# A change to a kernel

A Trainium2 kernel in Tile for eight cores. Each change is traced through the code before it is run; then its result is given, and at the end why.

## The inputs

From the reference program:

~~~python
kernel_name = 'mk_decoder_preln_d1_seqx_r8_758483'
~~~

The reference program's inputs, by name, type and shape, before any split over the cores:

~~~text
x: bfloat16 [16, 56, 128]
ctx_768: bfloat16 [16, 1500, 96]
L0_attn_W_qkv: bfloat16 [128, 384]
L0_attn_b_qkv: bfloat16 [384]
L0_attn_W_out: bfloat16 [128, 128]
L0_attn_b_out: bfloat16 [128]
L0_xattn_Wq: bfloat16 [128, 1024]
L0_xattn_Wkv: bfloat16 [96, 2048]
L0_xattn_Wproj: bfloat16 [1024, 128]
L0_xattn_bproj: bfloat16 [128]
L0_ffn_gate_w: bfloat16 [8, 128]
L0_ffn_ln_gamma: bfloat16 [128]
L0_ffn_ln_beta: bfloat16 [128]
L0_ffn_fc1s: bfloat16 [8, 512, 128]
L0_ffn_b1s: bfloat16 [8, 512]
L0_ffn_fc2s: bfloat16 [8, 128, 512]
L0_ffn_b2s: bfloat16 [8, 128]
~~~

## The kernel

This version passes the check below.

~~~python
import numpy as np
import ml_dtypes
import concourse.bass as bass
from concourse import mybir
F32 = mybir.dt.float32
BF = mybir.dt.bfloat16
FH = mybir.dt.float16
ALU = mybir.AluOpType
ACTF = mybir.ActivationFunctionType
AX = mybir.AxisListType
ENG = mybir.EngineType
EPS = 1e-5
ALL = [list(range(8))]
TIE = 2.0 ** -37
LO, HI = 1e-25, 1e18
def input_shard_spec():
    m = ("core_a", "core_b", "hbm")
    return {
        "x": (m, None, None),
        "ctx_768": (m, None, None),
        "L0_xattn_Wq": (None, m),
        "L0_xattn_Wproj": (m, None),
        "L0_ffn_fc1s": (m, None, None),
        "L0_ffn_fc2s": (m, None, None),
        "L0_ffn_b1s": (m, None),
    }
def _consts():
    p = np.arange(128)
    c = np.zeros((128, 16), np.float32)
    for j in range(4):
        c[:, j] = ((p // 8) % 4 == j)
    c[:, 4] = p < 127
    c[:, 5] = p == 127
    c[:, 6] = p % 64 < 56
    q = p % 64
    for e in range(8):
        c[:, 8 + e] = ((q < 24) & (q % 8 == e)) * 1.0 - ((q >= 32) & (q < 56) & ((q - 32) % 8 == e)) + ((q >= 56) & (q < 60))
    t = np.arange(896)
    idx = np.stack([-(t // 128) * 128 * TIE, -(t % 128) * TIE]).astype(ml_dtypes.bfloat16)
    own = np.zeros((8, 128, 128), np.float32)
    for r in range(8):
        i = 112 * r + np.where(p < 64, np.minimum(p, 55), 56 + np.minimum(p - 64, 55))
        for h in (0, 64):
            own[r, h:h + 24], own[r, h + 56:h + 58] = 1, 1
            own[r, h + 58], own[r, h + 59] = (i // 128) * 128 * TIE, (i % 128) * TIE
    own = own.astype(ml_dtypes.bfloat16)
    eo = np.zeros((128, 2, 56), np.float16)
    for b in range(2):
        for s in range(56):
            eo[64 * b + s, s % 2, 28 * b + s // 2] = 1
    return c, idx, own, eo
def kernel(tc, ins, outs):
    nc = tc.nc
    V, S, G, T, SY = nc.vector, nc.scalar, nc.gpsimd, nc.tensor, nc.sync
    out = outs[0]
    ins = {k: v[tuple(slice(None) for _ in v.shape)] for k, v in ins.items()}
    cnp, inp, onp, enp = _consts()
    ctab = nc.inline_tensor(cnp, name="ctab")
    itab = nc.inline_tensor(inp, name="itab")
    otab = nc.inline_tensor(onp, name="otab")
    etab = nc.inline_tensor(enp.reshape(128, 112), name="etab")
    with tc.sbuf_pool(name="sb", bufs=1) as sb, tc.psum_pool(name="ps", bufs=1) as ps, \
            tc.manual_schedule(engines={ENG.PE, ENG.DVE, ENG.Activation, ENG.SP, ENG.Pool}):
        def t(shape, dt, name, tag=None, bufs=None):
            return sb.tile(shape, dt, name=name, tag=tag or name, bufs=bufs or 1)
        def psS(name, shape=(128, 2, 512), dt=F32):
            return ps.tile(list(shape), dt, name=name, tag="S", bufs=2)
        def psO(i, name, shape=(128, 512), dt=F32):
            return ps.tile(list(shape), dt, name=name, tag=f"O{i}", bufs=1)
        def psM(shape, dt, name):
            return ps.tile(shape, dt, name=name, tag="M", bufs=2)
        def gather(dst, src):
            with tc.collective(replica_groups=ALL, shared_outs=[dst], sems=1) as cc:
                (rv,) = cc.sems
                cc.remote_dma_broadcast_einops(dst, src, remote_sem=rv, repeat="R p f -> S p R f")
                cc.wait_inc(rv, 16, acquire=[dst])
        xs = t([128, 128], BF, "xs")
        xflat = ins["x"].rearrange("b s d -> (b s) d")
        V.memset(xs[96:128, :], 0.0)
        wz = t([128, 512], BF, "wz")
        V.memset(wz[:], 0.0)
        def warm(dst, n, cols=512):
            for _ in range(n):
                T.matmul(dst[:, 0:cols], lhsT=wz[:, 0:128], rhs=wz[:, 0:cols], start=True, stop=True)
        SY.dma_start(xs[0:64, :], xflat[0:64])
        S.dma_start(xs[64:120, :], xflat[56:112])
        cst = t([128, 16], F32, "cst")
        SY.dma_start(cst[:], ctab[:, :])
        wqkv = t([128, 384], BF, "wqkv")
        S.dma_start(wqkv[:], ins["L0_attn_W_qkv"][:, :])
        wq2 = t([128, 128], BF, "wq2")
        SY.dma_start(wq2[:], ins["L0_xattn_Wq"][:, :])
        wp2 = t([128, 128], BF, "wp2")
        SY.dma_start(wp2[:], ins["L0_xattn_Wproj"][:, :])
        S.preload_act_table(ACTF.Exp)
        ident = t([128, 128], BF, "ident")
        V.memset(ident[:], 1.0)
        rows = t([3, 128], BF, "rows")
        rowp = t([1, 256], BF, "rowp")
        G.affine_select(out=ident[:], in_=ident[:], pattern=[[-1, 128]], compare_op=ALU.is_equal, fill=0.0, base=0, channel_multiplier=1)
        G.dma_start(rows[:], ins["L0_attn_b_qkv"].rearrange("(a b) -> a b", a=3))
        y1 = [t([125, 12, 97], BF, f"y{b}") for b in range(2)]
        G.memset(y1[0][:, :, 96:97], 1.0)
        G.memset(y1[1][:, :, 96:97], 1.0)
        P1 = t([128, 904], BF, "P1")
        G.memset(P1[:, 896:904], 1.0)
        pid = G.partition_id()
        identf = t([128, 128], F32, "identf")
        G.tensor_copy(identf[:], ident[:])
        identh = t([128, 128], FH, "identh")
        mhalf = t([128, 1], F32, "mhalf")
        V.memset(mhalf[:], -0.5)
        onesf = t([128, 128], BF, "onesf")
        G.memset(onesf[:], 1.0)
        ones1 = t([1, 128], BF, "ones1")
        V.memset(ones1[:], 1.0)
        v9 = t([128, 16, 9], FH, "v9")
        V.memset(v9[:], 0.0)
        V.memset(v9[0:56, :, 8:9], 1.0)
        V.memset(v9[64:120, :, 8:9], 1.0)
        oT = t([96, 16, 2, 64], FH, "oT")
        V.memset(oT[:, :, :, 56:64], 0.0)
        V.tensor_copy(identh[:], ident[:])
        wout = t([128, 128], BF, "wout")
        ysrc = [ins["ctx_768"][b].rearrange("(p t) c -> p t c", t=12) for b in range(2)]
        SY.dma_start(y1[0][0:112, :, 0:96], ysrc[0][0:112])
        SY.dma_start(y1[0][112:125, :, 0:96], ysrc[0][112:125])
        SY.dma_start(wout[:], ins["L0_attn_W_out"][:, :])
        f1 = t([128, 4, 128], BF, "f1")
        SY.dma_start(f1[:], ins["L0_ffn_fc1s"][0].rearrange("(c p) d -> p c d", p=128))
        f2 = t([128, 512], BF, "f2")
        SY.dma_start(f2[:], ins["L0_ffn_fc2s"][0])
        g8 = t([8, 128], BF, "g8")
        SY.dma_start(g8[:], ins["L0_ffn_gate_w"][:, :])
        rows2 = t([2, 128], BF, "rows2")
        SY.dma_start(rows2[0:1, :], ins["L0_ffn_ln_gamma"].unsqueeze(0))
        SY.dma_start(rows2[1:2, :], ins["L0_ffn_ln_beta"].unsqueeze(0))
        SY.dma_start(y1[1][0:112, :, 0:96], ysrc[1][0:112])
        SY.dma_start(y1[1][112:125, :, 0:96], ysrc[1][112:125])
        b1r = t([128, 512], BF, "b1r")
        SY.dma_start(b1r[:], ins["L0_ffn_b1s"][0].partition_broadcast(128))
        wk2 = t([96, 128], BF, "wk2")
        wv2 = t([96, 128], BF, "wv2")
        G.dma_start(wk2[:], ins["L0_xattn_Wkv"][:, bass.ds(pid * 128, 128)])
        def norm(src, tag, mid=None):
            st = t([128, 6], F32, tag + "st")
            mv = t([128, 2], F32, tag + "mv")
            ve = t([128, 1], F32, tag + "ve")
            rs = t([128, 1], F32, tag + "rs")
            V.bn_stats(st[:], src)
            V.bn_aggr(mv[:], st[:])
            V.tensor_scalar(ve[:], mv[:, 1:2], EPS, None, op0=ALU.add)
            G.tensor_tensor(rs[:], ve[:], mhalf[:], ALU.pow)
            if mid is not None:
                mid()
            xn = t([128, 128], FH, tag + "xn")
            V.tensor_scalar(xn[:], src, mv[:, 0:1], rs[:], op0=ALU.subtract, op1=ALU.mult)
            return xn
        xn = norm(xs[:], "l1")
        G.dma_start(wv2[:], ins["L0_xattn_Wkv"][:, bass.ds(pid * 128 + 1024, 128)])
        G.dma_start(rowp[:, 0:128], ins["L0_attn_b_out"].unsqueeze(0))
        G.dma_start(rowp[:, 128:256], ins["L0_xattn_bproj"].unsqueeze(0))
        w0 = psS("w0")[:, 0, :]
        warm(w0, 8)
        warm(w0, 1, 256)
        pr = psS("pr", (128, 3), BF)
        T.transpose(pr[:], rows[:], ident[0:3, 0:3])
        cols = t([128, 5], F32, "cols")
        S.copy(cols[:, 0:3], pr[:])
        cq = t([128, 1], F32, "cq")
        S.activation(cq[:], cols[:, 0:1], ACTF.Copy, scale=cst[:, 3:4])
        pt = psM([128, 128], FH, "pt1")
        T.transpose(pt[:], xn[:], identh[:])
        xnT = t([128, 128], FH, "xnT")
        V.tensor_copy(xnT[:], pt[:])
        warm(w0, 1, 256)
        pq_ = psM([128, 128], F32, "pq_")
        T.matmul(pq_[:], lhsT=wqkv[:, 0:128], rhs=xnT[:], start=True, stop=True)
        pk_ = psO(0, "pk_", (128, 128))
        T.matmul(pk_[:], lhsT=wqkv[:, 128:256], rhs=xnT[:], start=True, stop=True)
        pq2 = psO(1, "pq2", (128, 128))
        T.matmul(pq2[:], lhsT=wqkv[:, 0:128], rhs=xnT[:], start=True, stop=True)
        pv = psM([128, 128], F32, "pv")
        T.matmul(pv[:], lhsT=xnT[:], rhs=wqkv[:, 256:384], start=True, stop=True)
        qm = t([128, 3, 128], FH, "qm")
        qm3 = t([128, 128], FH, "qm3")
        kT = t([128, 128], FH, "kT")
        V.scalar_tensor_tensor(out=qm[:], in0=pq_[:].unsqueeze(1).to_broadcast([128, 3, 128]), scalar=cols[:, 0:1],
                               in1=cst[:, 0:3].unsqueeze(2).to_broadcast([128, 3, 128]), op0=ALU.add, op1=ALU.mult)
        S.activation(kT[:], pk_[:], ACTF.Identity, bias=cols[:, 1:2])
        S.activation(qm3[:], pq2[:], ACTF.Identity, scale=cst[:, 3:4], bias=cq[:])
        V.tensor_scalar(v9[:, :, 0:8], pv[:].rearrange("p (h d) -> p h d", d=8), cst[:, 6:7], None, op0=ALU.mult)
        warm(w0, 3)
        for half in range(2):
            s1 = psS(f"s1{half}")
            for g2 in range(2):
                g = half * 2 + g2
                gr = slice(32 * g, 32 * g + 32)
                for b in range(2):
                    T.matmul(s1[64 * b:64 * b + 64, g2, 0:168].rearrange("p (j q) -> p j q", j=3),
                             lhsT=kT[gr, 64 * b:64 * b + 64], rhs=qm[gr, :, 64 * b:64 * b + 56], start=True, stop=True)
                    T.matmul(s1[64 * b:64 * b + 64, g2, 168:224],
                             lhsT=kT[gr, 64 * b:64 * b + 64], rhs=qm3[gr, 64 * b:64 * b + 56], start=True, stop=True)
            S.activation(P1[:, half * 448:half * 448 + 448].rearrange("p (g c) -> p g c", g=2), s1[:, :, 0:224], ACTF.Exp)
        w1 = psO(1, "w1")
        warm(w1, 3)
        o1 = psM([128, 16, 9], F32, "o1")
        for h in range(16):
            for b in range(2):
                T.matmul(o1[64 * b:64 * b + 64, h, :], lhsT=P1[64 * b:64 * b + 64, h * 56:h * 56 + 64],
                         rhs=v9[64 * b:64 * b + 64, h, :], start=True, stop=True)
        gm = t([8, 1], F32, "gm")
        gc = t([8, 128], F32, "gc")
        gT = t([128, 8], F32, "gT")
        py0 = psS("py0", (96, 2, 8, 128), BF)
        def y0t(lo, hi):
            for k in range(lo, hi):
                T.transpose(py0[:, k // 6, k % 6, 0:125], y1[0][:, k, 0:96], ident[0:125, 0:125])
        pw = psM([128, 320], BF, "pw")
        T.transpose(pw[:, 0:128], wq2[:], ident[:])
        T.transpose(pw[:, 128:224], wk2[:], ident[0:96, 0:96])
        T.transpose(pw[:, 224:320], wv2[:], ident[0:96, 0:96])
        wT = t([128, 320], BF, "wT")
        S.copy(wT[:], pw[:])
        y0t(0, 4)
        warm(w1, 1)
        rcall = t([128, 30], F32, "rcall")
        rc1 = rcall[:, 0:16]
        V.reciprocal(rc1, o1[:, :, 8])
        on1 = t([128, 16, 8], FH, "on1")
        V.tensor_tensor(on1[:], o1[:, :, 0:8], rc1.unsqueeze(2).to_broadcast([128, 16, 8]), ALU.mult)
        pam = [psO(i, f"pam{i}") for i in range(2)]
        aw = t([128, 2, 96], FH, "aw")
        mw = t([96, 2, 128], FH, "mw")
        for i in range(2):
            r = slice(64 * i, 64 * i + 64)
            T.matmul(pam[i][:, 0:96], lhsT=wT[r, 0:128], rhs=wT[r, 128:224], start=True, stop=True)
            S.copy(aw[:, i, :], pam[i][:, 0:96])
        awa = t([128, 8, 192], FH, "awa")
        mwa = t([96, 8, 256], FH, "mwa")
        gather(awa[:], aw[:].rearrange("p a c -> p (a c)"))
        V.reduce_sum(gm[:], g8[:], axis=AX.X)
        V.tensor_scalar(gc[:], g8[:], 128.0, gm[:], op0=ALU.mult, op1=ALU.subtract)
        pa = psM([128, 128], FH, "pa")
        T.transpose(pa[:], on1[:].rearrange("p h d -> p (h d)"), identh[:])
        aT = t([128, 128], FH, "aT")
        V.tensor_scalar(aT[:], pa[:], cols[:, 2:3], float(1.0 / np.sqrt(128.0)), op0=ALU.add, op1=ALU.mult)
        y0t(4, 8)
        po = psM([128, 128], F32, "po")
        T.matmul(po[:], lhsT=ones1[:], rhs=rowp[:, 0:128], start=True, stop=False)
        T.matmul(po[:], lhsT=aT[:], rhs=wout[:], start=False, stop=True)
        x1 = t([128, 128], F32, "x1")
        V.tensor_tensor(x1[:], po[:], xs[:], ALU.add)
        y0t(8, 12)
        pgx = psM([128, 512], F32, "pgx")
        pgc = pgx[:, 0:8]
        T.transpose(pgc, gc[:], identf[0:8, 0:8])
        S.mul(gT[:], pgc, 1.0 / 128.0)
        for i in range(2):
            r = slice(64 * i, 64 * i + 64)
            T.matmul(pam[i][0:96, 128:256], lhsT=wT[r, 224:320], rhs=wp2[r, :], start=True, stop=True)
        yT = [t([97, 12, 128], BF, f"yT{b}") for b in range(2)]
        for i in range(2):
            S.copy(mw[:, i, :], pam[i][0:96, 128:256])
        S.copy(yT[0][0:96, :, 0:125].rearrange("p (a k) c -> p a k c", a=2), py0[:, :, 0:6, 0:125])
        C1 = t([128, 128], FH, "C1")
        G.affine_select(out=C1[:], in_=ident[:], pattern=[[0, 128]], compare_op=ALU.not_equal, fill=-1.0, base=-127, channel_multiplier=1)
        warm(pgx[:, 128:512], 1, 384)
        def mid():
            py = psO(0, "py10", (96, 6, 128), BF)
            for k in range(6):
                T.transpose(py[:, k, 0:125], y1[1][:, k, 0:96], ident[0:125, 0:125])
            V.tensor_copy(yT[1][0:96, 0:6, 0:125], py[:, :, 0:125])
        xn2 = norm(x1[:], "l2", mid)
        gather(mwa[:], mw[:].rearrange("p a c -> p (a c)"))
        pr2 = psM([128, 2], BF, "pr2")
        T.transpose(pr2[:], rows2[:], ident[0:2, 0:2])
        S.copy(cols[:, 3:5], pr2[:])
        LW = t([128, 128], FH, "LW")
        fT = t([128, 1024], FH, "fT")
        fraw = t([128, 512], BF, "fraw")
        fw = t([128, 8, 1024], FH, "fw")
        pf = psS("pf", (128, 2, 1024), BF)
        for c in range(4):
            T.transpose(pf[:, 0, 128 * c:128 * c + 128], f1[:, c, :], ident[:])
        for c in range(4):
            T.transpose(pf[:, 1, 128 * c:128 * c + 128], f2[:, 128 * c:128 * c + 128], ident[:])
        S.copy(fraw[:], pf[:, 0, 0:512])
        py11 = psO(1, "py11", (96, 6, 128), BF)
        for k in range(6):
            T.transpose(py11[:, k, 0:125], y1[1][:, 6 + k, 0:96], ident[0:125, 0:125])
        S.copy(yT[1][0:96, 6:12, 0:125], py11[:, :, 0:125])
        warm(pgx[:, 128:512], 1, 256)
        pt2 = psM([128, 128], FH, "pt2")
        T.transpose(pt2[:], xn2[:], identh[:])
        xn2T = t([128, 128], FH, "xn2T")
        V.tensor_copy(xn2T[:], pt2[:])
        qT = [[t([96, 448], FH, f"qT{b}{i}") for i in range(2)] for b in range(2)]
        def queries(b, i, eng):
            pq = psM([96, 448], F32, f"pq{b}{i}") if b == 0 else psO(i, f"pq{b}{i}", (96, 448))
            for k in range(8):
                h = 8 * i + k
                T.matmul(pq[:, k * 56:k * 56 + 56], lhsT=awa[:, h // 2, 96 * (h % 2):96 * (h % 2) + 96],
                         rhs=xn2T[:, 64 * b:64 * b + 56], start=True, stop=True)
            (eng.copy if eng is S else eng.tensor_copy)(qT[b][i][:], pq[:])
        queries(0, 0, V)
        queries(0, 1, S)
        V.tensor_copy(fT[:, 512:1024], pf[:, 1, 0:512])
        b2r = t([128, 1024], BF, "b2r")
        G.memset(b2r[:], 0.0)
        SY.dma_start(b2r[0:1, :], ins["L0_ffn_b2s"].rearrange("e d -> (e d)").unsqueeze(0))
        EO = t([128, 112], FH, "EO")
        SY.dma_start(EO[:], etab[:, :])
        spa = t([128, 8, 112], BF, "spa")
        G.memset(spa[:], 1.0)
        for h in (0, 64):
            SY.dma_start(spa[h + 56:h + 58].rearrange("p r f -> p (r f)"), itab[:, :])
        own = t([128, 128], BF, "own")
        G.dma_start(own[:], otab[bass.ds(pid, 1)].rearrange("r p f -> (r p) f"))
        sel = [t([128, 128], BF, f"sel{e}") for e in range(8)]
        EF = t([128, 112], F32, "EF")
        G.tensor_copy(EF[:], EO[:])
        hs = [t([128, 4, 2, 64], FH, f"hs{i}") for i in range(4)]
        for i in range(4):
            G.memset(hs[i][:, :, :, 56:64], 0.0)
        def side(i):
            if i in (0, 1):
                queries(1, i, V)
            if i == 2:
                V.tensor_scalar(LW[:], C1[:], cols[:, 3:4], None, op0=ALU.mult)
                V.tensor_copy(LW[:, 127:128], cols[:, 4:5])
            if i == 5:
                pf3 = psM([128, 512], F32, "pf3")
                T.matmul(pf3[:], lhsT=LW[:], rhs=fraw[:], start=True, stop=True)
                V.scalar_tensor_tensor(out=fT[:, 0:512], in0=b1r[:], scalar=cst[:, 5:6], in1=pf3[:], op0=ALU.mult, op1=ALU.add)
                gather(fw[:], fT[:])
        on1b = t([128, 3, 96], FH, "on1b")
        on = [t([128, 7, 96], FH, f"on{b}") for b in range(2)]
        rc = [[rcall[:, 16 + 7 * b + 4 * i:20 + 7 * b + 3 * i] for i in range(2)] for b in range(2)]
        oo = {}
        Ps = {}
        def smm(b, k):
            s2 = psS(f"s2{b}_{k}")
            for i in range(2):
                T.matmul(s2[0:125, i, 0:448], lhsT=yT[b][0:96, k, 0:125], rhs=qT[b][i][:], start=True, stop=True)
            P = t([125, 896], BF, f"P{b}_{k}", tag="P", bufs=5)
            S.activation(P[:].rearrange("p (a c) -> p a c", a=2), s2[0:125, :, 0:448], ACTF.Exp, scale=0.125)
            Ps[b, k] = P
        def pvmm(b, k):
            if k == 0:
                oo[b] = [psO(i, f"oo{b}{i}") if b == 0 else psM([128, 512], F32, f"oo{b}{i}") for i in range(2)]
            P = Ps.pop((b, k))
            for j in range(7):
                bank, col = (0, j) if j < 4 else (1, j - 4)
                T.matmul(oo[b][bank][:, col * 97:col * 97 + 97], lhsT=P[:, 128 * j:128 * j + 128], rhs=y1[b][:, k, :],
                         start=(k == 0 and j in (0, 4)), stop=(k == 11), skip_group_check=True)
        def normalize(b):
            for i, lo, n in ((0, 0, 4), (1, 4, 3)):
                o3 = oo[b][i][:, 0:97 * n].rearrange("p (j c) -> p j c", c=97)
                V.reciprocal(rc[b][i], o3[:, :, 96])
                V.tensor_tensor(on[b][:, lo:lo + n, :], o3[:, :, 0:96], rc[b][i].unsqueeze(2).to_broadcast([128, n, 96]), ALU.mult)
        pend = []
        for i in range(24):
            b, k = divmod(i, 12)
            smm(b, k)
            pend.append((b, k))
            lag = 2
            while len(pend) > lag:
                pvmm(*pend.pop(0))
                if pend[0] == (1, 0):
                    normalize(0)
            side(i)
            if i == 16:
                tc.mark_branch_hint_location("guard", hint=0, engines=[ENG.PE])
        pot0 = psO(0, "pot0", (96, 896), FH)
        for j in range(7):
            T.transpose(pot0[:, 128 * j:128 * j + 128], on[0][:, j, :], identh[:])
        V.tensor_copy(oT[:, :, 0, 0:56], pot0[:].rearrange("p (h s) -> p h s", s=56))
        for bk in pend:
            pvmm(*bk)
        w2 = psS("w2")[:, 0, :]
        warm(w2, 1)
        o3 = [oo[1][i][:, 0:97 * n].rearrange("p (j c) -> p j c", c=97) for i, n in ((0, 4), (1, 3))]
        for i in range(2):
            V.reciprocal(rc[1][i], o3[i][:, :, 96])
        for j in range(3):
            S.activation(on1b[:, j, :], o3[1][:, j, 0:96], ACTF.Copy, scale=rc[1][1][:, j:j + 1])
        V.tensor_tensor(on[1][:, 0:4, :], o3[0][:, :, 0:96], rc[1][0].unsqueeze(2).to_broadcast([128, 4, 96]), ALU.mult)
        ck = t([128, 30], F32, "ck")
        cnt = t([128, 1], F32, "cnt")
        flag = t([1, 1], mybir.dt.int32, "flag")
        V.tensor_scalar(ck[:], rcall[:], LO, HI, op0=ALU.max, op1=ALU.min)
        V.scalar_tensor_tensor(out=ck[:], in0=ck[:], scalar=1.0, in1=rcall[:], op0=ALU.mult, op1=ALU.is_equal, accum_out=cnt[:])
        pota = psO(1, "pota", (96, 512), FH)
        for j in range(4):
            T.transpose(pota[:, 128 * j:128 * j + 128], on[1][:, j, :], identh[:])
        V.tensor_copy(oT[:, 0:9, 1, 0:56], pota[:, 0:504].rearrange("p (h s) -> p h s", s=56))
        potb = psS("potb", (96, 512), FH)
        for j in range(3, 7):
            T.transpose(potb[:, 128 * j - 384:128 * j - 256], on[1][:, 3, :] if j == 3 else on1b[:, j - 4, :], identh[:])
        S.copy(oT[:, 9:16, 1, 0:56], potb[:, 120:512].rearrange("p (h s) -> p h s", s=56))
        S.preload_act_table(ACTF.Gelu_apprx_tanh)
        pfl = psM([1, 1], F32, "pfl")
        T.matmul(pfl[:], lhsT=cnt[:], rhs=mhalf[:], start=True, stop=True)
        V.tensor_scalar(flag[:], pfl[:], 1920.0, 2.0, op0=ALU.add, op1=ALU.mult)
        px = psM([128, 128], F32, "px")
        x2 = t([128, 128], F32, "x2")
        T.matmul(px[:], lhsT=ones1[:], rhs=rowp[:, 128:256], start=True, stop=False)
        for h in range(16):
            T.matmul(px[:], lhsT=oT[:, h].rearrange("p b s -> p (b s)"), rhs=mwa[:, h // 2, 128 * (h % 2):128 * (h % 2) + 128], start=False, stop=(h == 15))
        bad = nc.values_load(flag[0:1, 0:1], min_val=0, max_val=7680)
        def stable():
            for b in range(2):
                G.memset(yT[b][96:97], 1.0)
            sc = t([128, 16, 56], F32, "sc")
            mx = t([128, 16], F32, "mx")
            Pq = t([128, 16, 64], BF, "Pq")
            V.memset(Pq[:, :, 56:64], 0.0)
            for half in range(2):
                ss = psS(f"ss{half}")
                for g2 in range(2):
                    g = half * 2 + g2
                    gr = slice(32 * g, 32 * g + 32)
                    for j in range(4):
                        for b in range(2):
                            q = qm[gr, j, 64 * b:64 * b + 64] if j < 3 else qm3[gr, 64 * b:64 * b + 64]
                            T.matmul(ss[64 * b:64 * b + 64, g2, 56 * j:56 * j + 56], lhsT=q, rhs=kT[gr, 64 * b:64 * b + 56], start=True, stop=True)
                h8 = slice(8 * half, 8 * half + 8)
                for g2 in range(2):
                    h4 = slice(8 * half + 4 * g2, 8 * half + 4 * g2 + 4)
                    sv = ss[:, g2, 0:224].rearrange("p (j k) -> p j k", j=4)
                    V.tensor_reduce(mx[:, h4], sv, axis=AX.X, op=ALU.max)
                    V.tensor_tensor(sc[:, h4], sv, mx[:, h4].unsqueeze(2).to_broadcast([128, 4, 56]), ALU.subtract)
                S.activation(Pq[:, h8, 0:56], sc[:, h8], ACTF.Exp)
            vb = []
            for b in range(2):
                pvb = psO(b, f"pvb{b}")
                v_ = t([128, 16, 9], FH, f"vb{b}")
                for h2 in range(2):
                    T.matmul(pvb[64 * h2:64 * h2 + 64, 0:128], lhsT=xnT[:, 64 * b:64 * b + 64], rhs=wqkv[:, 256:384], start=True, stop=True)
                V.tensor_scalar(v_[:, :, 0:8], pvb[:, 0:128].rearrange("p (h d) -> p h d", d=8), cst[:, 6:7], None, op0=ALU.mult)
                V.tensor_copy(v_[:, :, 8:9], cst[:, 6:7].unsqueeze(1).to_broadcast([128, 16, 1]))
                vb.append(v_)
            os_ = [psO(h2, f"os{h2}") for h2 in range(2)]
            rs_ = t([128, 8, 2], F32, "rs_")
            ons = t([128, 8, 2, 8], FH, "ons")
            Pt = t([128, 128], BF, "Pt")
            Pqv = Pq[:].rearrange("p h k -> p (h k)")
            vf = t([128, 2, 18], FH, "vf")
            onr = t([128, 8, 18], F32, "onr")
            with tc.For_i(0, 8) as hp:
                pp = psS("pp", (128, 2, 1024), BF)
                T.transpose(pp[:, 0, 0:128], Pqv[:, bass.ds(hp * 128, 128)], ident[:])
                V.tensor_copy(Pt[:], pp[:, 0, 0:128])
                for b in range(2):
                    V.tensor_copy(vf[:, b, :], vb[b][:].rearrange("p h d -> p (h d)")[:, bass.ds(hp * 18, 18)])
                for h2 in range(2):
                    hr = slice(64 * h2, 64 * h2 + 64)
                    for b in range(2):
                        T.matmul(os_[h2][64 * b:64 * b + 64, 0:9], lhsT=Pt[hr, 64 * b:64 * b + 64], rhs=vf[hr, b, 9 * h2:9 * h2 + 9], start=True, stop=True)
                    V.tensor_copy(onr[:, bass.ds(hp, 1), 9 * h2:9 * h2 + 9], os_[h2][:, 0:9].unsqueeze(1))
            for h2 in range(2):
                ov_ = onr[:, :, 9 * h2:9 * h2 + 9]
                V.reciprocal(rs_[:, :, h2], ov_[:, :, 8])
                V.tensor_tensor(ons[:, :, h2, :], ov_[:, :, 0:8], rs_[:, :, h2].unsqueeze(2).to_broadcast([128, 8, 8]), ALU.mult)
            pas = psM([128, 128], FH, "pas")
            T.transpose(pas[:], ons[:].rearrange("p a h d -> p (a h d)"), identh[:])
            aTs = t([128, 128], FH, "aTs")
            V.tensor_scalar(aTs[:], pas[:], cols[:, 2:3], float(1.0 / np.sqrt(128.0)), op0=ALU.add, op1=ALU.mult)
            pos = psM([128, 128], F32, "pos")
            T.matmul(pos[:], lhsT=ones1[:], rhs=rowp[:, 0:128], start=True, stop=False)
            T.matmul(pos[:], lhsT=aTs[:], rhs=wout[:], start=False, stop=True)
            V.tensor_tensor(x1[:], pos[:], xs[:], ALU.add)
            xns = norm(x1[:], "l2s")
            pts = psM([128, 128], FH, "pts")
            T.transpose(pts[:], xns[:], identh[:])
            V.tensor_copy(xn2T[:], pts[:])
            qF = [t([97, 896], FH, f"qF{b}") for b in range(2)]
            onS = t([128, 7, 96], FH, "onS")
            rcs = t([128, 7], F32, "rcs")
            mm = t([128, 2], F32, "mm")
            nm = t([128, 1], FH, "nm")
            Pf = t([125, 896], BF, "Pf")
            with tc.For_i(0, 8) as c:
                pqs = psO(0, "pqs", (96, 2, 128))
                for i in range(2):
                    T.matmul(pqs[:, i, :], lhsT=awa[:, bass.ds(c, 1), 96 * i:96 * i + 96].rearrange("p a c -> p (a c)"), rhs=xn2T[:], start=True, stop=True)
                for b in range(2):
                    V.tensor_copy(qF[b][0:96, bass.ds(c * 112, 112)].rearrange("p (a s) -> p a s", a=2), pqs[:, :, 64 * b:64 * b + 56])
            for b in range(2):
                pm = psM([1, 896], FH, f"pm{b}")
                with tc.For_i(0, 7) as j:
                    sa = psS(f"sa{b}")
                    sb_ = psS(f"sb{b}")
                    for k3 in range(3):
                        dst = sa[:, k3, 0:500] if k3 < 2 else sb_[:, 0, 0:500]
                        T.matmul(dst.rearrange("p (a c) -> p a c", a=4), lhsT=qF[b][0:96, bass.ds(j * 128, 128)],
                                 rhs=yT[b][0:96, 4 * k3:4 * k3 + 4, 0:125], start=True, stop=True)
                    V.tensor_reduce(mm[:, 0:1], sa[:, :, 0:500], axis=AX.XY, op=ALU.max)
                    V.tensor_reduce(mm[:, 1:2], sb_[:, 0, 0:500], axis=AX.X, op=ALU.max)
                    V.tensor_scalar(nm[:], mm[:, 0:1], mm[:, 1:2], -1.0, op0=ALU.max, op1=ALU.mult)
                    T.transpose(pm[0:1, bass.ds(j * 128, 128)], nm[:], identh[:])
                V.tensor_copy(qF[b][96:97, :], pm[:])
                of = [psO(i, f"of{b}{i}") for i in range(2)]
                for i in range(2):
                    T.matmul(of[i][:, 0:388], lhsT=wz[:, 0:128], rhs=wz[:, 0:388], start=True, stop=False, skip_group_check=True)
                with tc.For_i(0, 12) as k:
                    sx = psS(f"sx{b}")
                    for i in range(2):
                        T.matmul(sx[0:125, i, 0:448], lhsT=yT[b][:, bass.ds(k, 1), 0:125].rearrange("p a c -> p (a c)"), rhs=qF[b][:, 448 * i:448 * i + 448], start=True, stop=True)
                    S.activation(Pf[:].rearrange("p (a c) -> p a c", a=2), sx[0:125, :, 0:448], ACTF.Exp, scale=0.125)
                    for j in range(7):
                        bank, col = (0, j) if j < 4 else (1, j - 4)
                        T.matmul(of[bank][:, col * 97:col * 97 + 97], lhsT=Pf[:, 128 * j:128 * j + 128], rhs=y1[b][:, bass.ds(k, 1), :].rearrange("p a c -> p (a c)"),
                                 start=False, stop=False, skip_group_check=True)
                for i, lo, n in ((0, 0, 4), (1, 4, 3)):
                    o4 = of[i][:, 0:97 * n].rearrange("p (j c) -> p j c", c=97)
                    V.reciprocal(rcs[:, lo:lo + n], o4[:, :, 96])
                    V.tensor_tensor(onS[:, lo:lo + n, :], o4[:, :, 0:96], rcs[:, lo:lo + n].unsqueeze(2).to_broadcast([128, n, 96]), ALU.mult)
                pot = psM([96, 896], FH, f"pots{b}")
                with tc.For_i(0, 7) as j:
                    T.transpose(pot[:, bass.ds(j * 128, 128)], onS[:, bass.ds(j, 1), :].rearrange("p a c -> p (a c)"), identh[:])
                V.tensor_copy(oT[:, :, b, 0:56], pot[:].rearrange("p (h s) -> p h s", s=56))
            T.matmul(px[:], lhsT=ones1[:], rhs=rowp[:, 128:256], start=True, stop=False, skip_group_check=True)
            oTv = oT[:].rearrange("p h b s -> p (h b s)")
            with tc.For_i(0, 8) as c:
                for i in range(2):
                    T.matmul(px[:], lhsT=oTv[:, bass.ds(c * 256 + 128 * i, 128)], rhs=mwa[:, bass.ds(c, 1), 128 * i:128 * i + 128].rearrange("p a c -> p (a c)"),
                             start=False, stop=False, skip_group_check=True)
            S.preload_act_table(ACTF.Gelu_apprx_tanh)
        with tc.If(bad != 0, preferred_fallthrough_block=True, label="guard"):
            stable()
        V.tensor_tensor(x2[:], px[:], x1[:], ALU.add)
        pxt = psM([128, 128], F32, "pxt")
        T.transpose(pxt[:], x2[:], identf[:])
        w4 = psS("w4")[:, 0, :]
        warm(w4, 2)
        x2T = t([128, 128], F32, "x2T")
        S.copy(x2T[:], pxt[:])
        st3 = t([128, 6], F32, "st3")
        mv3 = t([128, 2], F32, "mv3")
        V.bn_stats(st3[:], x2[:])
        V.bn_aggr(mv3[:], st3[:])
        ve3 = t([128, 2], F32, "ve3")
        V.tensor_scalar(ve3[:, 0:1], mv3[:, 1:2], EPS, None, op0=ALU.add)
        V.tensor_scalar(ve3[:, 1:2], mv3[:, 1:2], 1.0 + EPS, EPS * EPS, op0=ALU.mult, op1=ALU.add)
        rs3 = t([128, 2], F32, "rs3")
        G.tensor_tensor(rs3[:], ve3[:], mhalf[:].to_broadcast([128, 2]), ALU.pow)
        pg = psS("pg", (128, 8))
        T.matmul(pg[:], lhsT=x2T[:], rhs=gT[:], start=True, stop=True)
        oe = [psO(i, f"oe{i}") for i in range(2)]
        for i in range(2):
            T.matmul(oe[i][:], lhsT=onesf[:], rhs=b2r[:, 512 * i:512 * i + 512], start=True, stop=False, skip_group_check=True)
        v3 = t([128, 3, 8], F32, "v3")
        th = t([128, 8], F32, "th")
        S.activation(th[:], pg[:], ACTF.Tanh, scale=rs3[:, 0:1])
        z = t([128, 128], FH, "z")
        V.tensor_scalar(z[:], x2[:], mv3[:, 0:1], rs3[:, 1:2], op0=ALU.subtract, op1=ALU.mult)
        u = t([128, 128], F32, "u")
        xu = t([128, 128], F32, "xu")
        pz = psM([128, 128], FH, "pz")
        T.transpose(pz[:], z[:], identh[:])
        zT = t([128, 128], FH, "zT")
        S.activation(zT[:], pz[:], ACTF.Identity, scale=cst[:, 4:5], bias=cst[:, 5:6])
        V.tensor_scalar(v3[:, 0, :], th[:], 1.0, 0.5, op0=ALU.add, op1=ALU.mult)
        vb = v3[:].rearrange("p a e -> p (a e)").bitcast(BF).rearrange("p (n two) -> p n two", two=2)[:, :, 1]
        V.tensor_tensor(v3[:, 1, :], v3[:, 0, :], vb[:, 0:8], ALU.subtract)
        V.tensor_tensor(v3[:, 2, :], v3[:, 1, :], vb[:, 8:16], ALU.subtract)
        warm(w4, 1)
        V.tensor_scalar(u[:], x2[:], mv3[:, 0:1], rs3[:, 0:1], op0=ALU.subtract, op1=ALU.mult)
        psp = psM([128, 128], BF, "psp")
        for h in (0, 32, 96):
            T.transpose(psp[h:h + 24, :], vb, ident[:])
        warm(w4, 1)
        spT = t([24, 112], BF, "spT")
        V.tensor_copy(spT[:].rearrange("p (b s) -> p b s", b=2), psp[0:24, :].rearrange("p (b s) -> p b s", b=2)[:, :, 0:56])
        gather(spa[0:24], spT[:])
        for h in (32, 96):
            V.tensor_copy(own[h:h + 24, :], psp[h:h + 24, :])
        for e in range(4):
            V.tensor_scalar(sel[e][:], own[:], cst[:, 8 + e:9 + e], None, op0=ALU.mult)
        V.tensor_copy(spa[64:88], spa[0:24])
        V.tensor_tensor(xu[:], x2[:], u[:], ALU.add)
        Ev = t([128, 4, 112], FH, "Ev")
        for e in range(4, 8):
            G.tensor_scalar(sel[e][:], own[:], cst[:, 8 + e:9 + e], None, op0=ALU.mult)
        for e in range(4):
            G.tensor_scalar(Ev[:, e, :], EO[:], v3[:, 0, 4 + e:5 + e], None, op0=ALU.mult)
        oes = [t([128, 4, 128], FH, f"oes{i}") for i in range(2)]
        zv = zT[:].rearrange("p (b s) -> p b s", b=2)[:, :, 0:56]
        def fc1(e):
            ph = psS(f"ph{e}")[:, 0, 0:448] if e < 2 else psM([128, 448], F32, f"ph{e}")[:]
            for c in range(4):
                T.matmul(ph[:, 112 * c:112 * c + 112].rearrange("p (b s) -> p b s", b=2),
                         lhsT=fw[:, e, 128 * c:128 * c + 128], rhs=zv, start=True, stop=True)
            S.activation(hs[e % 4][:, :, :, 0:56], ph.rearrange("p (c b s) -> p c b s", b=2, s=56), ACTF.Gelu_apprx_tanh)
        def fc2(e):
            for c in range(4):
                T.matmul(oe[e // 4][:, (e % 4) * 128:(e % 4) * 128 + 128], lhsT=hs[e % 4][:, c].rearrange("p b s -> p (b s)"),
                         rhs=fw[:, e, 512 + 128 * c:640 + 128 * c], start=False, stop=(c == 3), skip_group_check=True)
        dw = [t([128, 112], FH, f"dw{e}") for e in range(8)]
        acts = (5, 7)
        rank = [t([128, 2], F32, f"rank{e}") for e in range(8)]
        dds = {}
        def dmm(e):
            if e in acts:
                dds[e] = [psM([128, 448], F32, f"dd{e}{i}") for i in range(2)]
                ap = [d[:] for d in dds[e]]
            else:
                dds[e] = psS(f"dd{e}")
                ap = [dds[e][:, i, 0:448] for i in range(2)]
            for i in range(2):
                r = slice(64 * i, 64 * i + 64)
                T.matmul(ap[i], lhsT=sel[e][r], rhs=spa[r, 4 * i:4 * i + 4, :], start=True, stop=True)
        def rk(e):
            dd = dds.pop(e)
            if e in acts:
                for i in range(2):
                    jk = t([128, 448], BF, f"jk{e}{i}", tag="jka", bufs=1)
                    S.activation(jk[:], dd[i][:], ACTF.Sign, accum_out=rank[e][:, i:i + 1])
            else:
                jk = t([128, 2, 448], BF, f"jk{e}", tag="jkv", bufs=2)
                V.tensor_scalar(jk[:], dd[:, :, 0:448], 0.0, None, op0=ALU.is_gt, op1=ALU.add, accum_out=rank[e][:, 0:1])
        def weigh(e):
            thr = 111.5
            if e in acts:
                th_ = t([128, 1], F32, f"thr{e}")
                V.tensor_scalar(th_[:], rank[e][:, 1:2], -1.0, -672.0, op0=ALU.mult, op1=ALU.add)
                thr = th_[:]
            if e < 4:
                w = t([128, 1], F32, f"w{e}")
                V.scalar_tensor_tensor(out=w[:], in0=rank[e][:, 0:1], scalar=thr, in1=v3[:, 0, e:e + 1], op0=ALU.is_lt, op1=ALU.mult)
                G.tensor_scalar(dw[e][:], EO[:], w[:], None, op0=ALU.mult)
            else:
                V.scalar_tensor_tensor(out=dw[e][:], in0=rank[e][:, 0:1].to_broadcast([128, 112]), scalar=thr,
                                       in1=Ev[:, e - 4, :], op0=ALU.is_lt, op1=ALU.mult)
        def comb(e, stop=False):
            for i in range(2):
                T.matmul(res[i][:], lhsT=dw[e][:, 56 * i:56 * i + 56], rhs=oes[e // 4][:, e % 4, :], start=False, stop=stop, skip_group_check=True)
        for e in range(4):
            fc1(e)
        fc2(0)
        dmm(0)
        rk(0)
        fc2(1)
        dmm(1)
        rk(1)
        fc1(4)
        fc2(2)
        fc1(5)
        fc2(3)
        weigh(0)
        dmm(2)
        rk(2)
        S.copy(oes[0][:], oe[0][:].rearrange("p (e d) -> p e d", e=4))
        fc1(6)
        fc2(4)
        weigh(1)
        dmm(3)
        rk(3)
        fc1(7)
        fc2(5)
        weigh(2)
        dmm(4)
        rk(4)
        fc2(6)
        dmm(5)
        rk(5)
        fc2(7)
        weigh(3)
        dmm(6)
        rk(6)
        S.copy(oes[1][:], oe[1][:].rearrange("p (e d) -> p e d", e=4))
        dmm(7)
        rk(7)
        weigh(4)
        res = [psO(i, f"res{i}", (56, 128)) for i in range(2)]
        for i in range(2):
            T.matmul(res[i][:], lhsT=EF[:, 56 * i:56 * i + 56], rhs=xu[:], start=True, stop=False, skip_group_check=True)
        for e in range(5):
            comb(e)
        weigh(5)
        comb(5)
        weigh(6)
        comb(6)
        weigh(7)
        comb(7, True)
        ro = t([56, 256], BF, "ro")
        V.tensor_copy(ro[:, 0:128], res[0][:])
        S.copy(ro[:, 128:256], res[1][:])
        every = t([56, 8, 256], BF, "every")
        gather(every[:], ro[:])
        ov = out.rearrange("(r b) s e -> r (b s e)", r=8).rearrange("r (p f) -> p r f", f=256)
        SY.dma_start(ov, every[:])
~~~

## The check

Each version is built for the chip and then run in the instruction-level simulator with its race detector on. The run must end, and the outputs must be finite and agree with the reference within bounds. A version can fail by a data race, a semaphore race, a deadlock, NaN or inf, wrong values, a read of memory that it has not written, or a refusal by the build. The simulator fills memory that was never written with NaN and refuses most reads of bytes that still belong to an earlier tile. Tile gives a tile its slot at its first write; tiles of one tag take their slots in the order in which the code first writes them, while other ready work may be reordered; a deadlock over slots is found when the kernel is built. The race detector takes semaphore waits and drains, with what follows from them, as order. Queue order serves between TensorE's matmuls and transposes, except in the row-tile case below; on another engine it does not order a compute instruction's write after an earlier compute instruction's read, whatever the distance. It also counts as data races, when nothing orders them, two engines on one PSUM bank and 32-partition quadrant, reads included; two matmuls from different row tiles of one tiling mode into one bank and quadrant; and two Pool instructions in which different Q7 cores both read or both write the same 16 partitions, the cores being counted from each operand's start partition. A wait on an engine's compute instruction covers its earlier compute instructions. Most reads of SBUF or PSUM bytes last written under another tensor's name are refused, padding included.

## Change 1, to the kernel above

~~~diff
--- before.py
+++ after.py
@@ -422,15 +422,13 @@
                     g = half * 2 + g2
                     gr = slice(32 * g, 32 * g + 32)
                     for j in range(4):
-                        for b in range(2):
-                            q = qm[gr, j, 64 * b:64 * b + 64] if j < 3 else qm3[gr, 64 * b:64 * b + 64]
-                            T.matmul(ss[64 * b:64 * b + 64, g2, 56 * j:56 * j + 56], lhsT=q, rhs=kT[gr, 64 * b:64 * b + 56], start=True, stop=True)
+                        T.matmul(ss[:, g2, 128 * j:128 * j + 128], lhsT=qm[gr, j, :] if j < 3 else qm3[gr, :], rhs=kT[gr, :], start=True, stop=True)
                 h8 = slice(8 * half, 8 * half + 8)
-                for g2 in range(2):
-                    h4 = slice(8 * half + 4 * g2, 8 * half + 4 * g2 + 4)
-                    sv = ss[:, g2, 0:224].rearrange("p (j k) -> p j k", j=4)
-                    V.tensor_reduce(mx[:, h4], sv, axis=AX.X, op=ALU.max)
-                    V.tensor_tensor(sc[:, h4], sv, mx[:, h4].unsqueeze(2).to_broadcast([128, 4, 56]), ALU.subtract)
+                for b in range(2):
+                    tr = slice(64 * b, 64 * b + 64)
+                    sv = ss[tr].rearrange("p g (j k) -> p (g j) k", j=4)[:, :, 64 * b:64 * b + 56]
+                    V.tensor_reduce(mx[tr, h8], sv, axis=AX.X, op=ALU.max)
+                    V.tensor_tensor(sc[tr, h8], sv, mx[tr, h8].unsqueeze(2).to_broadcast([64, 8, 56]), ALU.subtract)
                 S.activation(Pq[:, h8, 0:56], sc[:, h8], ACTF.Exp)
             vb = []
             for b in range(2):
@@ -480,16 +478,16 @@
             rcs = t([128, 7], F32, "rcs")
             mm = t([128, 2], F32, "mm")
             nm = t([128, 1], FH, "nm")
-            Pf = t([125, 896], BF, "Pf")
+            Pf = [t([125, 896], BF, f"Pf{b}") for b in range(2)]
             with tc.For_i(0, 8) as c:
                 pqs = psO(0, "pqs", (96, 2, 128))
                 for i in range(2):
                     T.matmul(pqs[:, i, :], lhsT=awa[:, bass.ds(c, 1), 96 * i:96 * i + 96].rearrange("p a c -> p (a c)"), rhs=xn2T[:], start=True, stop=True)
                 for b in range(2):
                     V.tensor_copy(qF[b][0:96, bass.ds(c * 112, 112)].rearrange("p (a s) -> p a s", a=2), pqs[:, :, 64 * b:64 * b + 56])
-            for b in range(2):
-                pm = psM([1, 896], FH, f"pm{b}")
-                with tc.For_i(0, 7) as j:
+            pm = [psM([1, 896], FH, f"pm{b}") for b in range(2)]
+            with tc.For_i(0, 7) as j:
+                for b in range(2):
                     sa = psS(f"sa{b}")
                     sb_ = psS(f"sb{b}")
                     for k3 in range(3):
@@ -499,28 +497,32 @@
                     V.tensor_reduce(mm[:, 0:1], sa[:, :, 0:500], axis=AX.XY, op=ALU.max)
                     V.tensor_reduce(mm[:, 1:2], sb_[:, 0, 0:500], axis=AX.X, op=ALU.max)
                     V.tensor_scalar(nm[:], mm[:, 0:1], mm[:, 1:2], -1.0, op0=ALU.max, op1=ALU.mult)
-                    T.transpose(pm[0:1, bass.ds(j * 128, 128)], nm[:], identh[:])
-                V.tensor_copy(qF[b][96:97, :], pm[:])
-                of = [psO(i, f"of{b}{i}") for i in range(2)]
+                    T.transpose(pm[b][0:1, bass.ds(j * 128, 128)], nm[:], identh[:])
+            for b in range(2):
+                V.tensor_copy(qF[b][96:97, :], pm[b][:])
+            of = [[psO(i, f"of0{i}") if b == 0 else psM([128, 512], F32, f"of1{i}") for i in range(2)] for b in range(2)]
+            for b in range(2):
                 for i in range(2):
-                    T.matmul(of[i][:, 0:388], lhsT=wz[:, 0:128], rhs=wz[:, 0:388], start=True, stop=False, skip_group_check=True)
-                with tc.For_i(0, 12) as k:
+                    T.matmul(of[b][i][:, 0:388], lhsT=wz[:, 0:128], rhs=wz[:, 0:388], start=True, stop=False, skip_group_check=True)
+            with tc.For_i(0, 12) as k:
+                for b in range(2):
                     sx = psS(f"sx{b}")
                     for i in range(2):
                         T.matmul(sx[0:125, i, 0:448], lhsT=yT[b][:, bass.ds(k, 1), 0:125].rearrange("p a c -> p (a c)"), rhs=qF[b][:, 448 * i:448 * i + 448], start=True, stop=True)
-                    S.activation(Pf[:].rearrange("p (a c) -> p a c", a=2), sx[0:125, :, 0:448], ACTF.Exp, scale=0.125)
+                    S.activation(Pf[b][:].rearrange("p (a c) -> p a c", a=2), sx[0:125, :, 0:448], ACTF.Exp, scale=0.125)
                     for j in range(7):
                         bank, col = (0, j) if j < 4 else (1, j - 4)
-                        T.matmul(of[bank][:, col * 97:col * 97 + 97], lhsT=Pf[:, 128 * j:128 * j + 128], rhs=y1[b][:, bass.ds(k, 1), :].rearrange("p a c -> p (a c)"),
+                        T.matmul(of[b][bank][:, col * 97:col * 97 + 97], lhsT=Pf[b][:, 128 * j:128 * j + 128], rhs=y1[b][:, bass.ds(k, 1), :].rearrange("p a c -> p (a c)"),
                                  start=False, stop=False, skip_group_check=True)
+            for b in range(2):
                 for i, lo, n in ((0, 0, 4), (1, 4, 3)):
-                    o4 = of[i][:, 0:97 * n].rearrange("p (j c) -> p j c", c=97)
+                    o4 = of[b][i][:, 0:97 * n].rearrange("p (j c) -> p j c", c=97)
                     V.reciprocal(rcs[:, lo:lo + n], o4[:, :, 96])
                     V.tensor_tensor(onS[:, lo:lo + n, :], o4[:, :, 0:96], rcs[:, lo:lo + n].unsqueeze(2).to_broadcast([128, n, 96]), ALU.mult)
-                pot = psM([96, 896], FH, f"pots{b}")
-                with tc.For_i(0, 7) as j:
-                    T.transpose(pot[:, bass.ds(j * 128, 128)], onS[:, bass.ds(j, 1), :].rearrange("p a c -> p (a c)"), identh[:])
-                V.tensor_copy(oT[:, :, b, 0:56], pot[:].rearrange("p (h s) -> p h s", s=56))
+                pot = psS(f"pots{b}", (96, 2048), FH)
+                for j in range(7):
+                    T.transpose(pot[:, j * 128:j * 128 + 128], onS[:, j, :], identh[:])
+                V.tensor_copy(oT[:, :, b, 0:56], pot[:, 0:896].rearrange("p (h s) -> p h s", s=56))
             T.matmul(px[:], lhsT=ones1[:], rhs=rowp[:, 128:256], start=True, stop=False, skip_group_check=True)
             oTv = oT[:].rearrange("p h b s -> p (h b s)")
             with tc.For_i(0, 8) as c:
~~~

### Trace

1. The diff, hunk by hunk.
   - Hunk 1, scores in `stable()`: eight small matmuls per `g2` become four full ones, `ss[:, g2, 128 * j:128 * j + 128]`; the reduce and subtract go by partition half `tr` instead of by `g2`. Buffers: tag S, `mx`, `sc`.
   - Hunk 2: `Pf` becomes two SBUF tiles. `pm` becomes a list of two tag-M tiles made before a single `For_i(0, 7)`, with `b` now inside it.
   - Hunk 3: the transposes write `pm[b]`, and both copies into `qF[b][96:97]` follow the loop. `of` becomes 2x2: O0 and O1 for `b == 0`, two tag-M tiles `of10`, `of11` for `b == 1`. One `For_i(0, 12)` covers both `b`. `pot` moves from tag M to tag S and its loop is unrolled.

2. PSUM as laid out. An S tile is 2*512*4 = 4096 bytes, two banks, times 2 bufs = 4 banks. O0 and O1 take one bank each. M has bufs=2 at one bank each. The sum is 8 banks, all of PSUM, and no tag can have more slots than its `bufs`.

3. Hunk 1, matmul shapes. `lhsT=qm[gr, j, :]` is [32, 128] and `rhs=kT[gr, :]` is [32, 128], so the output is [128, 128]. j = 0 writes columns 0..127 and j = 3 writes 384..511, which ends exactly at the 2 KiB bank. All columns of `qm`, `qm3` and `kT` were written from `xnT`, whose 128 columns come from `xs`, with rows 120..127 zeroed by `V.memset(xs[96:128, :], 0.0)`. Could two row tiles meet in one bank? `g` sets the row tile and `g2` the bank, so each bank of one `ss` sees only one `g`; the next `half` takes a fresh tile. No conflict.

4. Hunk 1, the view. `ss[tr]` is [64, 2, 512]; `(j k)` with j=4 gives k=128, and g steps 512 = 4*128, so `(g j)` merges into 8 entries of step 128. The slice `64 * b:64 * b + 56` gives [64, 8, 56]. Entry 4*g2 + j is head 8*half + 4*g2 + j, the order of `h8`. For b = 1, rows 64..127 and keys 64..119 are the same block that the removed code placed in columns 56*j. `mx[tr, h8]` is [64, 8], matching the output, and the broadcast is [64, 8, 56]. The subtract has one PSUM input and one SBUF input, which the Trainium skill's PSUM page allows for VectorE (at most one tensor input from PSUM). Both halves of `sc` and `mx` are written before `S.activation(Pq[:, h8, 0:56], sc[:, h8], ACTF.Exp)`. This hunk is sound.

5. `Pf`: one more [125, 896] BF tile is 1792 bytes per partition, a small growth. Each `Pf[b]` is written in full by the Exp before the seven matmuls read it.

6. `pot` on tag S: (96, 2048) FH is 4096 bytes, the size of the other S tiles. j = 6 writes columns 768..895, byte 1792 at most, inside the first bank. Input `onS[:, j, :]` is FH with `identh` FH and FH output. The copy reads only 0:896, all written. S holds nothing long-lived here: `sa`, `sb_` and `sx` are consumed in each trip. Closed.

7. Who holds tag M during `stable()`? Before the guard come `pfl`, then `px = psM([128, 128], F32, "px")`. `px` has its first write in `T.matmul(px[:], lhsT=ones1[:], rhs=rowp[:, 128:256], start=True, stop=False)`, ahead of `values_load` and of the `If`, so it owns a slot on entry. Its last reader is `V.tensor_tensor(x2[:], px[:], x1[:], ALU.add)`, after the `If`. `pfl` is read by the `flag` computation, on which `bad` depends, so its slot frees. Inside `stable()`, exactly one M slot remains.

8. The removed code on that one slot: `pas` is written, then read into `aTs`; `pos` into `x1`; `pts` into `xn2T`; `pm0` into `qF[0]`; `pots0` into `oT`; then `pm1`, `pots1`. Each was finished before the next was first written, so one slot was enough.

9. The new code, `pm`. After `pts` is released, M is {`px`, free}. In the merged `For_i(0, 7)`, trip 0, b = 0: `T.transpose(pm[b][0:1, bass.ds(j * 128, 128)], nm[:], identh[:])` is the first write of `pm0`, taking the free slot: M is {`px`, `pm0`}. Then b = 1 of the same trip first writes `pm1`, which needs a third slot. Can either holder leave?
   - `pm0` still gets writes in trips 1..6 and is read only by `V.tensor_copy(qF[b][96:97, :], pm[b][:])` after the loop. The loop cannot end before `pm1`'s transpose in trip 0.
   - `px` is rewritten late in `stable()` (`T.matmul(px[:], ... start=True ...)` and the final accumulation) and read after the `If`, all behind this loop.

   Both releases lie behind the instruction that waits for a slot. That is a cycle.

10. Could the tile() call order or a deferred slot help? A slot is given at the first write, and both first writes lie in one loop body; the early `tile()` calls change nothing. Reordering cannot carry the post-loop copy ahead of the loop, as that copy needs all seven transposes of `pm0`.

11. The same at `of`: `of10` and `of11` are zeroed by `T.matmul(of[b][i][:, 0:388], ...)` and stay live through the 12-trip loop, while `px` holds its slot. Three tiles on two slots again, independently of step 9. In the main pass the pair `oo[1]` on tag M was possible because `px` had no write yet; here it has.

12. Does the guard hide this? The branch is decided at run time from `flag`, but `stable()` is always traced and scheduled. Slot allocation covers it even if `bad` is 0 and the body never runs, and a slot deadlock is found when the kernel is built.

13. Weighing. The score reshaping, the `Pf` pair and the move of `pot` to tag S close in steps 3 to 6. No operand or shape refusal appears before scheduling. Steps 9 and 11 each put three live tiles on the two slots of tag M, with `px` alive across the guard, on every schedule. The forecast is a slot deadlock reported by the build.

Verdict before the run: it deadlocks (chance of passing: 4 in 100).

### Result

The version deadlocked.

~~~text
concourse.bass_interp.DeadlockException: Deadlock detected!
Tile pm0_977 (needed by I-979, BassTileLoopBlock from kernel.py::489) is waiting for a slot of tag 'M' of pool 'ps' (bufs=2); only 1 of that tag's slots is held (by px_817), but this control-flow block can't start until as many are free as its body uses.
If the tiles on a line above must be live at the same time, raise bufs= for their tag or give some of them another tag.
Core 0, ins I-1009, InstTensorCopy from kernel.py::502 deadlocked waiting for instruction I-999, InstMatmult from kernel.py::500 to complete in instruction I-1009
Core 0, ins I-1009, InstTensorCopy from kernel.py::502 deadlocked waiting for instruction I-979, BassTileLoopBlock from kernel.py::489 to start in instruction I-1009
Core 0, ins I-1010, InstTensorCopy from kernel.py::502 deadlocked waiting for instruction I-1008, InstMatmult from kernel.py::500 to complete in instruction I-1010
Core 0, ins I-1010, InstTensorCopy from kernel.py::502 deadlocked waiting for instruction I-1009, InstTensorCopy from kernel.py::502 to start in instruction I-1010
Core 0, ins I-1015, InstMatmult from kernel.py::506 deadlocked waiting for instruction I-979, BassTileLoopBlock from kernel.py::489 to start in instruction I-1015
Core 0, ins I-1016, InstMatmult from kernel.py::506 deadlocked waiting for instruction I-1015, InstMatmult from kernel.py::506 to start in instruction I-1016
Core 0, ins I-1017, InstMatmult from kernel.py::506 deadlocked waiting for instruction I-1008, InstMatmult from kernel.py::500 to start in instruction I-1017
Core 0, ins I-1017, InstMatmult from kernel.py::506 deadlocked waiting for instruction I-1016, InstMatmult from kernel.py::506 to start in instruction I-1017
Core 0, ins I-1018, InstMatmult from kernel.py::506 deadlocked waiting for instruction I-1017, I
~~~

## Trying a fix

Step 9 found this fault: I-979, the merged seven-trip loop at line 489, needs slots for `pm0_977` and `pm1`, while `px_817` keeps one of tag M's two. Step 11's `of10` and `of11` repeat it. Both pairs must leave M; a release of `px` comes too late.

~~~diff
--- before.py
+++ after.py
@@ -486,5 +486,5 @@
                 for b in range(2):
                     V.tensor_copy(qF[b][0:96, bass.ds(c * 112, 112)].rearrange("p (a s) -> p a s", a=2), pqs[:, :, 64 * b:64 * b + 56])
-            pm = [psM([1, 896], FH, f"pm{b}") for b in range(2)]
+            pm = [psO(b, f"pm{b}", (1, 896), FH) for b in range(2)]
             with tc.For_i(0, 7) as j:
                 for b in range(2):
@@ -501,11 +501,12 @@
             for b in range(2):
                 V.tensor_copy(qF[b][96:97, :], pm[b][:])
-            of = [[psO(i, f"of0{i}") if b == 0 else psM([128, 512], F32, f"of1{i}") for i in range(2)] for b in range(2)]
+            of1 = psS("of1")
+            of = [[psO(i, f"of0{i}") for i in range(2)], [of1[:, i, :] for i in range(2)]]
             for b in range(2):
                 for i in range(2):
                     T.matmul(of[b][i][:, 0:388], lhsT=wz[:, 0:128], rhs=wz[:, 0:388], start=True, stop=False, skip_group_check=True)
             with tc.For_i(0, 12) as k:
+                sx = psS("sx")
                 for b in range(2):
-                    sx = psS(f"sx{b}")
                     for i in range(2):
                         T.matmul(sx[0:125, i, 0:448], lhsT=yT[b][:, bass.ds(k, 1), 0:125].rearrange("p a c -> p (a c)"), rhs=qF[b][:, 448 * i:448 * i + 448], start=True, stop=True)
~~~

`pm0` and `pm1` fit O0 and O1, idle between `pqs` and `of00`, `of01`. The second accumulator pair takes one S slot of two banks; one shared `sx` takes the other, its rewrite waiting for the Exp. With `px` this is seven banks. After the loop each `pots` tile uses the free S slot. The remaining risk is the build's slot count for the first loop's four S tiles, or a fault hidden in hunk 1; both look small. Chance of passing: 85 in 100.

The patched version passed the check.

The run confirms that the patched version builds and ends with outputs in bounds; it was not run on a chip. No printed line shows whether `bad` was nonzero in that run, so the pass does not by itself test the values that `stable()` computes. The patch cures the fault. "Both pairs must leave M" is false: one slot of M is free there, so one tile of each pair could have stayed. The move of `of10` and `of11` and the shared `sx` were not run alone. The patch gives up separate `sx0` and `sx1`.

## Why change 1 failed

The deciding rule is in the message: a control-flow block "can't start until as many are free as its body uses". Tiles that stay live through a loop therefore add to those held across it, and the sum has to fit `bufs`.

In the passing kernel each `b` had its own loops, one `pm` at a time on M and its accumulators on O0 and O1, so the one slot left beside `px` sufficed.

On a chip. The build stops while the instructions are being ordered, so no program exists and nothing reaches a chip.

On a chip. The build stops while the instructions are being ordered, so no program exists and nothing reaches a chip.

The trace in hindsight. The forecast was right. Steps 7 and 9 decided it.

Step 9 is false in one detail: "taking the free slot" in trip 0. By the message `pm0_977` is itself waiting, and the loop block does not start at all. The count of three tiles on two slots stands.

Step 6 holds for the version traced: "S holds nothing long-lived here". In the patched version `of1` sits on S through the twelve-trip loop, which leaves one slot for `sx`, and then for `pots0`.

The result settles that the runtime guard does not spare `stable()` (step 12). The second shortage, at `of` in step 11, was not run separately; the printed message names the wait for `pm0_977` and waits that lead back to it. The patched version has neither shortage.

To carry over. When two Tile loops are merged so that their PSUM tiles live together, count for each tag the most tiles first written in the loop body that are live at once, add those written before the loop and still used in it or after it, and compare the sum with `bufs`; where a tile not used in the body keeps a slot through the loop, as `px` does here, the sum must count every tile that the body uses, not only those live at once. Where no such tile keeps a slot through the loop, tiles that are read out before the next one is written, such as `sx0` and `sx1`, can share a slot.
